# A change to a kernel

A Trainium2 kernel in raw Bass. Each change is traced through the code before it is run; then its result is given, and at the end why.

## The inputs

From the reference program:

~~~python
kernel_name = 'mk_sandwich_d1_jaxref_r4_bc5a52'
~~~

The reference program's inputs, by name, type and shape:

~~~text
L0_attn_x: float32 [8, 512, 512]
L0_attn_Wq: float32 [512, 512]
L0_attn_bq: float32 [512]
L0_attn_Wk: float32 [128, 512]
L0_attn_bk: float32 [128]
L0_attn_Wv: float32 [128, 512]
L0_attn_bv: float32 [128]
L0_attn_Wo: float32 [512, 512]
L0_attn_bo: float32 [512]
L0_ffn_wa: float32 [512, 16]
L0_ffn_rg: float32 [16, 512, 256]
L0_ffn_rgb: float32 [16, 256]
L0_ffn_rw1: float32 [16, 512, 256]
L0_ffn_rb1: float32 [16, 256]
L0_ffn_rw2: float32 [16, 256, 512]
L0_ffn_rb2: float32 [16, 512]
L0_ffn_sg: float32 [2, 512, 256]
L0_ffn_sgb: float32 [2, 256]
L0_ffn_sw1: float32 [2, 512, 256]
L0_ffn_sb1: float32 [2, 256]
L0_ffn_sw2: float32 [2, 256, 512]
L0_ffn_sb2: float32 [2, 512]
~~~

## The kernel

This version passes the check below. Parts that the changes do not touch are left out, as marked.

~~~python
import numpy as np
import concourse.bass as bass
from concourse import mybir
from contextlib import ExitStack
from itertools import islice
F32 = mybir.dt.float32
F32R = mybir.dt.float32r
BF16 = mybir.dt.bfloat16
I32 = mybir.dt.int32
ALU = mybir.AluOpType
ACT = mybir.ActivationFunctionType
AX = mybir.AxisListType
B, T, D = 8, 512, 512
NQ, NKV, HD, GROUP = 16, 4, 32, 4
E, F, SH = 16, 256, 2
NT = B * T // 128
NS = 2 * NT + E - 1
NSLOT = 7
XW = 516
EPS = 1e-5
SCALE = float(HD) ** -0.5
class Engine:
    def __init__(self, sem):
        self.sem, self.count, self.seen, self.todo = sem, 0, {}, []
    def __call__(self, fn, *waits, signal=True):
        self.wait(*waits)
        if not signal:
            self.todo.append(fn)
            return None
        self.count += 1
        self.todo.append(lambda e, s=self.sem: fn(e).then_inc(s, 1))
        return (self.sem, self.count)
    def wait(self, *waits):
        for sem, value in waits:
            if self.seen.get(id(sem), 0) < value:
                self.seen[id(sem)] = value
                self.todo.append(lambda e, s=sem, v=value: e.wait_ge(s, v))
    def dma(self, stream, fn, *waits):
        self.wait(*waits)
        self.todo.append(lambda e, s=stream.sem: fn(e).then_inc(s, 16))
        stream.count += 16
        return (stream.sem, stream.count)
    def run(self, e):
        for fn in self.todo:
            fn(e)
class Stream:
    def __init__(self, sem):
        self.sem, self.count = sem, 0
    def all(self):
        return (self.sem, self.count)
class Slots:
    def __init__(self, n):
        self.n, self.at, self.free, self.busy = n, -1, [[] for _ in range(n)], [False] * n
    def take(self):
        self.at += 1
        while self.busy[self.at % self.n]:
            assert not all(self.busy)
            self.at += 1
        i = self.at % self.n
        self.busy[i] = True
        return i
    def done(self, i, tokens):
        self.free[i], self.busy[i] = tokens, False
def interleave(*threads):
    live = [[g, w, 0.0] for g, w in threads]
    while live:
        for t in list(live):
            t[2] += t[1]
            while t[2] >= 1.0:
                t[2] -= 1.0
                try:
                    next(t[0])
                except StopIteration:
                    live.remove(t)
                    break
def program(nc, x, wq, bq, wk, bk, wv, bv, wo, bo, wa, w1, b1, w2, b2, rb, trig, trigk, sel, out):
    XT = nc.dram_tensor("xt_scratch", [NT, 128, 1024], F32, kind="Internal").ap()
    XN = nc.dram_tensor("xn_scratch", [NT, 128, D], F32, kind="Internal").ap()
    X1 = nc.dram_tensor("x1_scratch", [NT, 128, D], F32, kind="Internal").ap()
    XS = nc.dram_tensor("xs_scratch", [NS * 128, XW], F32, kind="Internal").ap()
    YT = nc.dram_tensor("yt_scratch", [2 * NT * 128 + NS * 128, D], F32, kind="Internal").ap()
    x_t = x.rearrange("b (i p) d -> (b i) p d", p=128)
    out_t = out.rearrange("b (i p) d -> (b i) p d", p=128)
    ctx = ExitStack()
    with ctx:
        def sem(name):
            return ctx.enter_context(nc.semaphore(name))
        pe, act, dve, pool, sp = (Engine(sem(n)) for n in ("s_pe", "s_act", "s_dve", "s_pool", "s_sp"))
        bank = [ctx.enter_context(nc.psum_tensor(f"bank{i}", [128, 512], F32)) for i in range(8)]
        oh = ctx.enter_context(nc.sbuf_tensor("oh", [128, 2, NT, E], BF16))
        pw = ctx.enter_context(nc.sbuf_tensor("pw", [128, 2, NT], F32))
        iw = ctx.enter_context(nc.sbuf_tensor("iw", [128, 4, E], F32))
        ident = ctx.enter_context(nc.sbuf_tensor("ident", [128, 128], F32))
        ones = ctx.enter_context(nc.sbuf_tensor("ones", [2, 128], F32R))
        mhalf = ctx.enter_context(nc.sbuf_tensor("mhalf", [128, 4], F32))
        def here():
            return -(-nc.sbuf_base // 32) * 32
# ... lines 98 to 101 left out
        t_iw = pool(lambda e: e.iota(iw[:, :, :], pattern=[[0, 4], [-1, E]], base=E, channel_multiplier=0,
                                     allow_small_or_imprecise_dtypes=True))
        def split(src, hi, lo, w, hi_free=()):
            th = act(lambda e: e.activation(hi, src, ACT.Copy), *w, *hi_free)
            tl = dve(lambda e: e.tensor_tensor(lo, src, hi, ALU.subtract), th)
            return th, tl
        actx = ExitStack()
        with actx:
            def sb(name, shape, dt=F32):
                return actx.enter_context(nc.sbuf_tensor(name, shape, dt))
            low = here()
            wq_s = sb("wq_s", [128, 2, 4, 512], F32R)
            wk_s = sb("wk_s", [128, 2, 4, 128], F32R)
# ... lines 115 to 121 left out
            st = sb("st", [128, 4, 512], F32R)
            mid = here()
            Qs = sb("Qs", [97, 16, 512], F32R)
            Ks = sb("Ks", [97, 2, 4, 512], F32R)
            Vs = sb("Vs", [128, 2, 4, 4, 33])
            NP = 5
            P = sb("P", [128, NP, 512])
# ... lines 129 to 134 left out
            bv_s = sb("bv_s", [2, 128], F32R)
            bst = sb("bst", [128, 4, 6])
            mv = sb("mv", [128, 4, 2])
            ve = sb("ve", [128, 4])
            rs = sb("rs", [128, 4])
            high = here()
            wo_s = sb("wo_s", [128, 2, 4, 512], F32R)
            wa_s = sb("wa_s", [128, 2, 4, E], F32R)
            bo_s = sb("bo_s", [2, 512], F32R)
            sel_s = sb("sel_s", [48, 4, 128], F32R)
            yT = sb("yT", [128, 2, 4, 512])
            den = sb("den", [16, 2, 512])
            rc = sb("rc", [48, 512], F32R)
            ynr = sb("ynr", [128, 2, 512], F32R)
            af = sb("af", [128, 4, E])
            kk = sb("kk", [128, 4, E])
            rr = sb("rr", [128, 4, 1])
            pp = sb("pp", [128, 2, 4, 1])
            zero = sb("zero", [128, XW // 4])
            bst2 = sb("bst2", [128, 6])
            mv2 = sb("mv2", [128, 2])
            ve2 = sb("ve2", [128, 1])
            rs2 = sb("rs2", [128, 1])
            xr = sb("xr", [128, 512])
            x1 = sb("x1", [128, 512])
            xn = yn = sb("xn", [128, 512])
            xt2 = ynr
            d_x = Stream(sem("d_x"))
            x_first = sp.dma(d_x, lambda e: e.dma_start(xin[:, :, :], x[0].rearrange("(i p) d -> p i d", p=128)))
            ld = [Stream(sem(f"ld{i}")) for i in range(8)]
            flat = yT[:, :, :, :].rearrange("p a b c -> p a (b c)")
            pf = P[:, :, :].rearrange("p a b -> p (a b)")
            for dst, src in ((bq_s[:, :], bq), (bk_s[:, :], bk), (cs[:, :, :], trig), (ck[:, :, :], trigk)):
                t_c = sp.dma(ld[0], lambda e, d=dst, s=src: e.dma_start(d, s))
            def load_split(n, a, dst, src):
                tl = sp.dma(ld[n], lambda e: e.dma_start(a, src))
                th = act(lambda e: e.activation(dst(0), a, ACT.Copy), tl)
                return dve(lambda e: e.tensor_tensor(dst(1), a, dst(0), ALU.subtract), th)
            load_split(1, pf[:, 0:512], lambda h: wv_s[:, h, :, :].rearrange("p a b -> p (a b)"), wv)
            load_split(2, pf[:, 512:1024], lambda h: wk_s[:, h, :, :].rearrange("p a b -> p (a b)"), wk)
            load_split(3, flat[:, 0, :], lambda h: wq_s[:, h, :, :].rearrange("p a b -> p (a b)"), wq)
            load_split(4, flat[:, 1, :], lambda h: wo_s[:, h, :, :].rearrange("p a b -> p (a b)"), wo)
            load_split(5, pf[:, 1024:1024 + 4 * E], lambda h: wa_s[:, h, :, :].rearrange("p a b -> p (a b)"), wa)
            for m, (dst, src, n) in enumerate(((bv_s, bv, 128), (bo_s, bo, 512))):
                a, q = x1[0:2, 0:n], xr[0:2, 0:n]
                row = rc[0:2, 0:n]
                w = [t3] if m else []
                tl = sp.dma(ld[6], lambda e, a=a, s=src: e.dma_start(a, s), *w)
                th = act(lambda e, a=a, r=row: e.activation(r, a, ACT.Copy), tl, *w)
                t1 = dve(lambda e, a=a, r=row, q=q: e.tensor_tensor(q, a, r, ALU.subtract), th)
                t2 = act(lambda e, d=dst, q=q: e.activation(d[0:2, :], q, ACT.Copy), t1)
                t3 = act(lambda e, d=dst, r=row: e.activation(d[0:1, :], r[0:1, :], ACT.Copy), t2)
            tl = sp.dma(ld[7], lambda e: e.dma_start(xn[0:48, :], sel))
            t_w = act(lambda e: e.activation(sel_s[:, :, :].rearrange("p a b -> p (a b)"), xn[0:48, :], ACT.Copy), tl)
            t_rc0 = dve(lambda e: e.memset(rc[:, :].bitcast(F32), 0.0), t_w, (dve.sem, dve.count))
            t_ones = dve(lambda e: e.memset(ones[:, :].bitcast(F32), 1.0))
            t_v1 = dve(lambda e: e.memset(Vs[:, :, :, :, 32:33], 1.0))
# ... lines 192 to 195 left out
            t_zero = pool(lambda e: e.memset(zero[:, :], 0.0))
            setup = [t_c, t_w, t_rc0, t_ones, t_v1, t_km, t_id, t_mh]
            m_bank = bank[2:5]
            G = Slots(2)
            M = Slots(3)
            U = Slots(2)
            Y = Slots(1)
            PS = Slots(NP)
            YR = Slots(2)
            d_q = [Stream(sem(f"d_q{i}")) for i in range(2)]
            d_k = [Stream(sem(f"d_k{i}")) for i in range(2)]
            d_m = [Stream(sem(f"d_m{i}")) for i in range(2)]
            d_y = [Stream(sem(f"d_y{i}")) for i in range(2)]
            d_xr = Stream(sem("d_xr"))
            d_st = [Stream(sem(f"d_st{i}")) for i in range(B)]
            xin_free = []
            xT_free, st_free, rp_free = [], [], []
            q_free = [[], [], [], []]
            k_free, v_free = [[], []], [[], []]
            mx_free, mT_free = [[], []], [[], []]
            yT_free, den_free = [[], []], [[], []]
            q_ok, k_ok, v_ok, m_ok, y_ok = {}, {}, {}, {}, {}
            xT_ok = {}
            def products(ps, n, lhs, rhs, waits, first=True, last_=True):
                tok = None
                for k in range(n):
                    for j, (a, b_) in enumerate(((0, 0), (0, 1), (1, 0))):
                        s, e_ = first and k == 0 and j == 0, last_ and k == n - 1 and j == 2
                        tok = pe(lambda e, l=lhs(a, k), r=rhs(b_, k), s=s, z=e_: e.matmul(ps, l, r, start=s, stop=z),
                                 *waits, signal=e_)
                        waits = ()
                return tok
            def prep(b):
                t_l = x_first if b == 0 else sp.dma(
                    d_x, lambda e: e.dma_start(xin[:, :, :], x[b].rearrange("(i p) d -> p i d", p=128)), *xin_free)
                yield
                for i in range(4):
                    t_b = dve(lambda e, i=i, bst=bst: e.bn_stats(bst[:, i, :], xin[:, i, :]), t_l)
                for i in range(4):
                    t_m = dve(lambda e, i=i, mv=mv, bst=bst: e.bn_aggr(mv[:, i, :], bst[:, i, :]), t_b)
                yield
                t_v = pool(lambda e, ve=ve, mv=mv: e.tensor_scalar(ve[:, :], mv[:, :, 1], EPS, None, ALU.add), t_m)
                t_r = pool(lambda e, rs=rs, ve=ve: e.tensor_tensor(rs[:, :], ve[:, :], mhalf[:, :], ALU.pow), t_v, t_mh)
                yield
                t_n = [dve(lambda e, i=i, mv=mv, rs=rs: e.tensor_scalar(xin[:, i, :], xin[:, i, :], mv[:, i, 0:1], rs[:, i:i + 1],
                                                          ALU.subtract, ALU.mult), t_r) for i in range(4)]
                yield
                oks = []
                for i in range(4):
                    g = G.take()
                    ps = bank[g]
                    for k in range(4):
                        t_p = pe(lambda e, i=i, k=k, ps=ps: e.transpose(ps[:, k * 128:(k + 1) * 128],
                                                                 xin[:, i, k * 128:(k + 1) * 128], ident[:, :]),
                                 t_n[i], *G.free[g], *setup, signal=k == 3)
                    v = ps[:, :].rearrange("p (k t) -> p k t", k=4)
                    th, tl = split(v, xT[:, 0, :, i * 128:(i + 1) * 128], xT[:, 1, :, i * 128:(i + 1) * 128], [t_p], xT_free)
# ... lines 253 to 280 left out
            def rope_a(pa, ra, ba, tab, n, t_p):
                o = slice(0, n)
                for j in range(2):
                    t = dve(lambda e, j=j: e.scalar_tensor_tensor(rp[o, j, :], pa[ra, :], ba, tab[ra, j, :], ALU.add, ALU.mult),
                            t_p, *rp_free)
                return t
            def rope_b(pb, rb_, bb, tab, n, t_p):
                o = slice(0, n)
                t = None
                for j in range(2):
                    w = [t] if t else []
                    t1 = dve(lambda e, j=j: e.scalar_tensor_tensor(tmp[o, :], pb[rb_, :], bb, tab[rb_, 1 - j, :],
                                                                 ALU.add, ALU.mult), t_p, *w)
                    t = dve(lambda e, j=j: e.tensor_tensor(rp[o, j, :], rp[o, j, :], tmp[o, :],
                                                           ALU.add if j else ALU.subtract), t1)
                return t1, t
# ... lines 297 to 339 left out
            def maxima(b, g):
                kb, mb = b % 2, g % 2
                later = []
                def reduce(m, parts, t_p):
                    for h, i, at in parts:
                        n = 128 * (i + 1)
                        o = 4 * (h % 4) + i
                        t_m = dve(lambda e, at=at, o=o, n=n: e.tensor_tensor_reduce(
                            out=m_bank[m][:, at:at + n], in0=m_bank[m][:, at:at + n], in1=msk[:, 512 - n:512], scale=1.0,
                            scalar=-3e38, op0=ALU.add, op1=ALU.max, accum_out=mx[:, mb, o:o + 1]),
                            t_p, t_msk, *mx_free[mb])
                    M.done(m, [t_m])
                    return t_m
# ... lines 353 to 368 left out
                q = M.take()
                t_p = pe(lambda e: e.transpose(m_bank[q][0:16, 0:128], mx[:, mb, :], ident[:, :]), t_m, *M.free[q])
                t_c = act(lambda e: e.activation(mT[:, mb, :], m_bank[q][0:16, 0:128], ACT.Copy), t_p, *mT_free[mb])
                M.done(q, [t_c])
                mx_free[mb] = [t_p]
# ... lines 374 to 378 left out
            def value(h, pieces, over, b, g):
                kb = yb = b % 2
                y = Y.take()
                ps = bank[7]
                toks = []
                for j, (kc, p, at, t_a) in enumerate(pieces):
                    n = 512 - 128 * kc
                    toks.append((p, pe(lambda e, kc=kc, p=p, at=at, n=n, j=j: e.matmul(
                        ps[0:33, kc * 128:512], Vs[:, kb, kc, g, :], P[:, p, at:at + n], start=j == 0, stop=j == 3),
                        t_a, v_ok[b], *Y.free[y])))
                for p in over:
                    PS.done(p, [toks[-1][1]])
                r = YR.take()
                t_c = act(lambda e, r=r: e.activation(yraw[:, r, :], ps[0:33, :], ACT.Copy), toks[-1][1], *YR.free[r])
                Y.done(y, [t_c])
                hh = h % 4
                sp.dma(d_y[r], lambda e, r=r, hh=hh: e.dma_start(yT[32 * hh:32 * hh + 32, yb, g, :], yraw[0:32, r, :]),
                       t_c, *yT_free[yb])
                t = sp.dma(d_y[r], lambda e, r=r, h=h: e.dma_start(den[h:h + 1, yb, :], yraw[32:33, r, :]),
                           t_c, *den_free[yb])
                YR.done(r, [t])
                if h % 4 == 3:
                    q_free[g] = [toks[-1][1]]
                    if g == 3:
                        k_free[kb], v_free[kb] = [toks[-1][1]], [toks[-1][1]]
                        y_ok[b] = [d.all() for d in d_y]
                yield
            def heads(b, g):
                kb, yb = b % 2, b % 2
                def unit(parts, diag):
                    m, p = U.take(), PS.take()
                    for h, kc, at in parts:
                        n = 512 - 128 * kc
                        t_p = pe(lambda e, m=m, h=h, kc=kc, at=at, n=n: e.matmul(
                            bank[5 + m][:, at:at + n], Ks[0:97, kb, g, kc * 128:(kc + 1) * 128],
                            Qs[0:97, h, kc * 128:512], start=True, stop=True),
                            q_ok[b, g // 2], k_ok[b], m_ok[b, g], *U.free[m])
                    t_e = act(lambda e, m=m, p=p: e.activation(P[:, p, :], bank[5 + m][:, :], ACT.Exp, scale=SCALE),
                              t_p, *PS.free[p])
                    U.done(m, [t_e])
                    if len(diag) == 1:
                        v, pat = P[:, p, 0:128], [[1, 128]]
                    else:
                        st_ = diag[1]
                        v = bass_strided(P, p, st_)
                        pat = [[0, 2], [1, 128]]
                    t_a = pool(lambda e, v=v, pat=pat: e.affine_select(out=v, in_=v, compare_op=ALU.is_ge, fill=0.0, base=0,
                                                                     pattern=pat, channel_multiplier=-1), t_e)
                    return p, t_a
                def bass_strided(P_, p, step):
                    if step == 256:
                        return P_[:, p, :].rearrange("p (a b) -> p a b", a=2)[:, :, 0:128]
                    return P_[:, p, :].rearrange("p (a b) -> p a b", a=4)[:, 0:4:3, :]
                for p in range(2):
                    h0, h1 = 4 * g + 2 * p, 4 * g + 2 * p + 1
                    p0, t0 = unit([(h0, 0, 0)], [0])
                    yield
                    p1, t1 = unit([(h0, 1, 0), (h0, 3, 384)], [0, 384])
                    yield
                    if carry:
                        for _ in value(*carry.pop()):
                            yield
                    p2, t2 = unit([(h0, 2, 0), (h1, 2, 256)], [0, 256])
                    yield
                    p3, t3 = unit([(h1, 0, 0)], [0])
                    yield
                    for _ in value(h0, [(0, p0, 0, t0), (1, p1, 0, t1), (2, p2, 0, t2), (3, p1, 384, t1)], [p0, p1], b, g):
                        yield
                    p4, t4 = unit([(h1, 1, 0), (h1, 3, 384)], [0, 384])
                    yield
                    carry.append((h1, [(0, p3, 0, t3), (1, p4, 0, t4), (2, p2, 256, t2), (3, p4, 384, t4)], [p2, p3, p4], b, g))
            af_free = []
            def bc(a):
                return a.to_broadcast([128, 4, E])
            rc_free = []
            tail_free = {"xr": [t3], "x1": [t3], "xn": [t_w], "xt": []}
            def tail(b):
                yb = b % 2
                while b not in y_ok:
                    yield
                for j in range(4):
                    c_ = slice(128 * j, 128 * j + 128)
                    t_r = dve(lambda e, c_=c_: e.reciprocal(den[:, yb, c_], den[:, yb, c_]), *y_ok[b])
                    yield
                t_h = act(lambda e: e.activation(rc[0:16, :], den[:, yb, :], ACT.Copy), t_r, *rc_free)
                t_l = dve(lambda e: e.tensor_tensor(rc[32:48, :], den[:, yb, :], rc[0:16, :], ALU.subtract), t_h)
                den_free[yb] = [t_l]
                yield
                yield
                for i in range(4):
                    t = 4 * b + i
                    tk = slice(i * 128, (i + 1) * 128)
                    t_x = sp.dma(d_xr, lambda e, t=t: e.dma_start(xr[:, :], x_t[t]), *tail_free["xr"])
                    g = G.take()
                    for q in range(4):
                        t_p = pe(lambda e, q=q, g=g, tk=tk: e.matmul(bank[g][:, q * 128:(q + 1) * 128], sel_s[:, q, :], rc[:, tk],
                                                         start=True, stop=True), t_l, *G.free[g], signal=q == 3)
                    t_rb_ = t_p
                    t_y = dve(lambda e, g=g, tk=tk: e.tensor_tensor(yn[:, :].rearrange("p (q t) -> p q t", q=4), yT[:, yb, :, tk],
                                                        bank[g][:, :].rearrange("p (q t) -> p q t", q=4), ALU.mult), t_p, *tail_free["xn"])
                    G.done(g, [t_y])
                    th = act(lambda e: e.activation(ynr[:, 0, :], yn[:, :], ACT.Copy), t_y, *tail_free["xt"])
                    yield
                    tl = dve(lambda e: e.tensor_tensor(ynr[:, 1, :], yn[:, :], ynr[:, 0, :], ALU.subtract), th)
                    yield
                    g = G.take()
                    ps = bank[g]
                    products(ps[:, :], 4, lambda a, k: ynr[:, a, k * 128:(k + 1) * 128], lambda a, k: wo_s[:, a, k, :],
                             [tl, *G.free[g]], last_=False)
                    t_p = pe(lambda e, ps=ps: e.matmul(ps[:, :], ones[0:2, :], bo_s[0:2, :], start=False, stop=True))
                    yield
                    t_b = dve(lambda e, ps=ps: e.bn_stats(bst2[:, :], ps[:, :]), t_p)
                    t_m = dve(lambda e: e.bn_aggr(mv2[:, :], bst2[:, :]), t_b)
                    t_v = pool(lambda e: e.tensor_scalar(ve2[:, :], mv2[:, 1:2], EPS, None, ALU.add), t_m)
                    t_r = pool(lambda e: e.tensor_tensor(rs2[:, :], ve2[:, :], mhalf[:, 0:1], ALU.pow), t_v)
                    yield
                    t_z = dve(lambda e, ps=ps: e.tensor_scalar(x1[:, :], ps[:, :], mv2[:, 0:1], rs2[:, 0:1],
                                                               ALU.subtract, ALU.mult), t_r, *tail_free["x1"])
                    G.done(g, [t_z])
                    t_z = dve(lambda e: e.tensor_tensor(x1[:, :], x1[:, :], xr[:, :], ALU.add), t_z, t_x)
                    tail_free["xr"] = [t_z]
                    s1 = sp.dma(d_st[b], lambda e, t=t: e.dma_start(X1[t], x1[:, :]), t_z)
                    t_b = dve(lambda e: e.bn_stats(bst2[:, :], x1[:, :]), t_z)
                    t_m = dve(lambda e: e.bn_aggr(mv2[:, :], bst2[:, :]), t_b)
                    t_v = pool(lambda e: e.tensor_scalar(ve2[:, :], mv2[:, 1:2], EPS, None, ALU.add), t_m)
                    t_r = pool(lambda e: e.tensor_tensor(rs2[:, :], ve2[:, :], mhalf[:, 0:1], ALU.pow), t_v)
                    yield
                    t_n = dve(lambda e: e.tensor_scalar(xn[:, :], x1[:, :], mv2[:, 0:1], rs2[:, 0:1],
                                                        ALU.subtract, ALU.mult), t_r, *tail_free["xn"])
                    s2 = sp.dma(d_st[b], lambda e, t=t: e.dma_start(XN[t], xn[:, :]), t_n)
                    tail_free["x1"] = [t_n, s2]
                    yield
                    g = G.take()
                    ps = bank[g]
                    for k in range(4):
                        t_p = pe(lambda e, k=k, ps=ps: e.transpose(ps[:, k * 128:(k + 1) * 128], xn[:, k * 128:(k + 1) * 128],
                                                            ident[:, :]), t_n, *G.free[g], signal=k == 3)
                    th, tl = split(ps[:, :], xt2[:, 0, :], xt2[:, 1, :], [t_p], tail_free["xt"])
                    G.done(g, [th, tl])
                    s3 = sp.dma(d_st[b], lambda e, t=t: e.dma_start(XT[t], xt2[:, :, :].bitcast(F32).rearrange("p a b -> p (a b)")), tl)
                    tail_free["xn"] = [t_p, s3]
                    yield
                    yield
                    g = G.take()
                    t_p = products(bank[g][:, 0:E], 4, lambda a, k: xt2[:, a, k * 128:(k + 1) * 128],
                                   lambda a, k: wa_s[:, a, k, :], [tl, *G.free[g]])
                    t_g = act(lambda e, g=g, i=i: e.activation(af[:, i, :], bank[g][:, 0:E], ACT.Exp, scale=-1.0),
                              t_p, *af_free)
                    G.done(g, [t_g])
                    tail_free["xt"] = [t_p, s3]
                    yield
                yT_free[yb] = [t_y]
                rc_free[:] = [t_rb_]
                yield
                bt = slice(4 * b, 4 * b + 4)
                t = dve(lambda e: e.tensor_scalar(af[:, :, :], af[:, :, :], 1.0, None, ALU.add), t_g)
                t = dve(lambda e: e.reciprocal(af[:, :, :], af[:, :, :]), t)
                for n in range(2):
                    t = dve(lambda e, n=n: e.tensor_reduce(pp[:, n, :, :], af[:, :, :], AX.X, ALU.max), t)
                    t = dve(lambda e, n=n: e.tensor_tensor(kk[:, :, :], af[:, :, :], bc(pp[:, n, :, :]), ALU.is_equal), t)
                    t = dve(lambda e: e.tensor_tensor(kk[:, :, :], kk[:, :, :], iw[:, :, :], ALU.mult), t, t_iw)
                    t = dve(lambda e: e.tensor_reduce(rr[:, :, :], kk[:, :, :], AX.X, ALU.max), t)
                    t = dve(lambda e: e.tensor_tensor(kk[:, :, :], iw[:, :, :], bc(rr[:, :, :]), ALU.is_equal), t)
                    t = dve(lambda e, n=n: e.tensor_copy(oh[:, n, bt, :], kk[:, :, :]), t)
                    if n == 0:
                        t = dve(lambda e: e.scalar_tensor_tensor(
                            af[:, :, :].rearrange("p a b -> p (a b)"), kk[:, :, :].rearrange("p a b -> p (a b)"), -4.0,
                            af[:, :, :].rearrange("p a b -> p (a b)"), ALU.mult, ALU.add), t)
                    yield
                af_free[:] = [t]
                t = dve(lambda e: e.tensor_tensor(rr[:, :, :], pp[:, 0, :, :], pp[:, 1, :, :], ALU.add), t)
                t = dve(lambda e: e.reciprocal(rr[:, :, :], rr[:, :, :]), t)
                for n in range(2):
                    t = dve(lambda e, n=n: e.tensor_tensor(pp[:, n, :, :], pp[:, n, :, :], rr[:, :, :], ALU.mult), t)
                    t = dve(lambda e, n=n: e.tensor_copy(pw[:, n, bt], pp[:, n, :, 0]), t)
                af_free[:] = [t]
                n0, n1 = NS * b // B, NS * (b + 1) // B
                for n in range(n0, n1):
                    sp.dma(d_st[b], lambda e, n=n: e.dma_start(
                        XS[128 * n:128 * n + 128, :].rearrange("p (a c) -> p a c", a=4),
                        zero[:, :].rearrange("p (o c) -> p o c", o=1).to_broadcast([128, 4, XW // 4])), t_zero)
                yield
            def chain(*gens):
                for g in gens:
                    yield from g
            def schedule(b, g):
                side = []
# ... lines 566 to 577 left out
                return side
            wst = nc.alloc_sbuf_tensor_at("wst", [128, 3072], F32, offset=low)
            ws = nc.alloc_sbuf_tensor_at("ws", [128, SH, 2, 3072], F32R, offset=low + 12288)
            assert low + 12288 + SH * 24576 <= mid
            d_w = Stream(sem("d_w"))
            w_free, w_ok = [], []
            def early():
                w_free[:] = [xT_free[0], rp_free[0], st_free[0], xin_free[0], d_x.all()]
                for x_ in range(SH):
                    t0 = sp.dma(d_w, lambda e, x_=x_: e.dma_start(wst[:, 0:2048], w1[x_]), *w_free)
                    t0 = sp.dma(d_w, lambda e, x_=x_: e.dma_start(wst[:, 2048:3072], w2[x_]))
                    yield
                    for j in range(6):
                        c_ = slice(512 * j, 512 * (j + 1))
                        th = act(lambda e, x_=x_, c_=c_: e.activation(ws[:, x_, 0, c_], wst[:, c_], ACT.Copy), t0, *(w_free if j == 0 else ()))
                        yield
                        tl = dve(lambda e, x_=x_, c_=c_: e.tensor_tensor(ws[:, x_, 1, c_], wst[:, c_], ws[:, x_, 0, c_], ALU.subtract), th)
                        yield
                    w_free[:] = [tl]
                w_ok.append(tl)
            tails = None
            interleave((chain(prep(0), proj(0, 0), maxima(0, 0)), 1))
            for b in range(B):
                if b:
                    tails = tail(b - 1)
                for g in range(4):
                    side = schedule(b, g)
                    if tails is not None:
                        n = 13
                        side.append((islice(tails, n), n))
                    if b == B - 1 and g == 1:
                        weights = early()
                    if b == B - 1 and g >= 1:
                        side.append((islice(weights, 12), 12))
                    interleave((heads(b, g), 1), *[(q, n / 14) for q, n in side])
                if tails is not None:
                    interleave((tails, 1))
            interleave((value(*carry.pop()), 1))
            interleave((tail(B - 1), 1), (weights, 1))
            attention_done = [(pe.sem, pe.count), (act.sem, act.count), (dve.sem, dve.count), (pool.sem, pool.count),
                              *[d.all() for d in d_st]] + [d.all() for d in d_y]
        fctx = ExitStack()
        with fctx:
            def sb(name, shape, dt=F32):
                return fctx.enter_context(nc.sbuf_tensor(name, shape, dt))
            assert here() == low
            taken = sb("taken", [128, 5 * 3072])
            assert here() == low + 5 * 12288
            wr = sb("wr", [128, 3, 3072])
            ring = nc.alloc_sbuf_tensor_at("ring", [128, NSLOT, 3072], F32, offset=low + 12288)
            acc = sb("acc", [128, NT, 512])
            comb = sb("comb", [128, NT, E])
            bs = sb("bs", [2, SH, 1024], F32R)
            rb_s = sb("rb_s", [48, 512], F32R)
            b2r = sb("b2r", [16, 512])
            xg = nc.alloc_sbuf_tensor_at("xg", [128, 2, 1024], F32, offset=here())
            xt = sb("xt", [128, 2, 1024], F32R)
            xs = sb("xs", [128, 2, 2, XW])
            gl = sb("gl", [128, 2, 256])
            hb = sb("hb", [128, 2, 256])
            hr = nc.alloc_sbuf_tensor_at("hr", [128, 2, 2, 256], F32, offset=here())
            hT = sb("hT", [128, 2, 2, 256], F32R)
            cT = sb("cT", [16, 2, 128])
            pos = sb("pos", [128, 2, NT], I32)
            tab = sb("tab", [1, 3, 80], I32)
# ... lines 643 to 653 left out
            GU, TR, OU = Slots(3), Slots(2), Slots(3)
            bw = wst[0:2, 0:1024]
            for x_ in range(SH):
                t0 = sp.dma(d_w, lambda e, x_=x_: e.dma_start(bw[:, 0:512], b1[x_]), *w_free)
                t0 = sp.dma(d_w, lambda e, x_=x_: e.dma_start(bw[:, 512:1024], b2[x_]))
                th = act(lambda e, x_=x_: e.activation(bs[:, x_, :], bw, ACT.Copy), t0)
                tb = dve(lambda e, x_=x_: e.tensor_tensor(wst[0:2, 1024:2048], bw, bs[:, x_, :], ALU.subtract), th)
                tb = act(lambda e, x_=x_: e.activation(bs[:, x_, :], wst[0:2, 1024:2048], ACT.Copy), tb)
                tb = act(lambda e, x_=x_: e.activation(bs[0:1, x_, :], bw[0:1, :], ACT.Copy), tb)
                w_free = [tb]
            w_ok.append(tb)
            t0 = sp.dma(d_w, lambda e: e.dma_start(wst[0:48, 0:512], rb), *w_free)
            t0 = sp.dma(d_w, lambda e: e.dma_start(b2r[:, :], b2[SH:SH + E, 0, :]), *start)
            th = act(lambda e: e.activation(rb_s[:, :], wst[0:48, 0:512], ACT.Copy), t0)
            tb = dve(lambda e: e.tensor_tensor(wst[32:48, 512:1024], wst[32:48, 0:512], rb_s[32:48, :], ALU.subtract), th)
            t_rb = act(lambda e: e.activation(rb_s[32:48, :], wst[32:48, 512:1024], ACT.Copy), tb)
            def prods(ps, n, lhs, rhs, waits, first=True):
                for k in range(n):
                    for j, (a, b_) in enumerate(((0, 0), (0, 1), (1, 0))):
                        pe(lambda e, l=lhs(a, k), r=rhs(b_, k), s=(first and k == 0 and j == 0): e.matmul(
                            ps, l, r, start=s, stop=False), *waits, signal=False)
                        waits = ()
            def pwb(n):
                return pw[:, n, :].rearrange("p (t o) -> p t o", o=1).to_broadcast([128, NT, E])
            cmb2 = wr[:, 2, 0:NT * E].rearrange("p (t e) -> p t e", e=E)
            t = dve(lambda e: e.tensor_tensor(comb[:, :, :], oh[:, 0, :, :], pwb(0), ALU.mult), *start)
            t = dve(lambda e: e.tensor_tensor(cmb2[:, :, :], oh[:, 1, :, :], pwb(1), ALU.mult), *start)
            t_comb = dve(lambda e: e.tensor_tensor(comb[:, :, :], comb[:, :, :], cmb2[:, :, :], ALU.add), t)
            t_wi = pool(lambda e: e.iota(wd[:, :, :, 1], pattern=[[NT * 128, 2], [128, NT]], base=1, channel_multiplier=1,
                                         allow_small_or_imprecise_dtypes=True), *start)
            t_own = pool(lambda e: e.iota(own[:, :], pattern=[[128, 80]], base=2 * NT * 128 + 1, channel_multiplier=1,
                                          allow_small_or_imprecise_dtypes=True), *start)
            t_wd = dve(lambda e: e.tensor_copy(wd[:, :, :, 0], pw[:, :, :]), *start)
            rt = {}
            def router():
# ... lines 689 to 697 left out
                t_io = pool(lambda e: e.iota(io[:, 0:512], pattern=[[0, E], [128, 32]], base=0, channel_multiplier=0,
                                             allow_small_or_imprecise_dtypes=True), *start)
                t_pi = pool(lambda e: e.iota(pidx[0:16, :], pattern=[[0, 1]], base=0, channel_multiplier=1,
                                             allow_small_or_imprecise_dtypes=True), t_io)
                t_pj = pool(lambda e: e.iota(pidx[32:48, :], pattern=[[0, 1]], base=0, channel_multiplier=1,
                                             allow_small_or_imprecise_dtypes=True), t_pi)
                t_m = dve(lambda e: e.tensor_tensor(mb, oh[:, 0, :, :].rearrange("p t e -> p (t e)"),
                                                    oh[:, 1, :, :].rearrange("p t e -> p (t e)"), ALU.add), *start)
                g0 = GU.take()
                t_r = pe(lambda e: e.matmul(bank[g0][:, :], upper[:, :], mb, start=True, stop=True), t_m, t_u, *start)
                g1 = GU.take()
                t_c = pe(lambda e: e.matmul(bank[g1][:, :], one_b[:, :], mb, start=True, stop=True), t_o)
# ... lines 710 to 794 left out
            def load(t):
                if t < NT:
                    s = t % 2
                    xt_ok[t] = sp.dma(d_xt[s], lambda e: e.dma_start(xt[:, s, :].bitcast(F32), XT[t]), *xt_free[s])
            def load_rows(t):
                if t < NT:
                    s = t % 2
                    for n in range(2):
                        xs_ok[t] = sp.dma(d_xs[s], lambda e, n=n: e.dma_start(xs[:, s, n, 0:512], XN[t]), *xs_free[s])
            def turn(n, t_h):
                q = n % 2
                r = TR.take()
                for k in range(2):
                    t_p = pe(lambda e, k=k: e.transpose(bank[3 + r][:, k * 128:(k + 1) * 128], hb[:, q, k * 128:(k + 1) * 128],
                                                   ident[:, :]), t_h, *TR.free[r], signal=k == 1)
                state["hb"][q] = [t_p]
                th = act(lambda e: e.activation(hT[:, q, 0, :], bank[3 + r][:, 0:256], ACT.Copy), t_p, *state["hT"][q])
                tl = dve(lambda e: e.tensor_tensor(hT[:, q, 1, :], bank[3 + r][:, 0:256], hT[:, q, 0, :], ALU.subtract), th)
                TR.done(r, [tl])
                return tl
            def shared():
# ... lines 816 to 819 left out
                N = SH * NT
# ... lines 821 to 913 left out
                def go(e):
                    ex = e.value_load(tab[0:1, 0, j:j + 1], min_val=0, max_val=E - 1)
                    sl = e.value_load(tab[0:1, 1, j:j + 1], min_val=0, max_val=NSLOT - 1)
                    fl = e.value_load(tab[0:1, 2, j:j + 1], min_val=0, max_val=1)
                    go.v = (ex, sl, fl)
                    return e.dma_start(ring[:, bass.ds(sl, 1), 0:2048], w1[bass.ds(ex + SH, 1)], cond=fl)
                def go2(e):
                    ex, sl, fl = go.v
                    go.v = None
                    return e.dma_start(ring[:, bass.ds(sl, 1), 2048:3072], w2[bass.ds(ex + SH, 1)], cond=fl)
# ... lines 924 to 926 left out
            def fetch_x(j):
                if j >= NS:
                    return
                s = j % 4
                xr_ok[j] = sp.dma(d_xr2[s], lambda e: e.dma_start(xr3[:, s, :], XS[128 * j:128 * j + 128, :]),
                                  *xr_free[s], *moved)
# ... lines 933 to 961 left out
                    def getreg(e, n=n):
                        reg[n] = e.value_load(tab[0:1, 1, n:n + 1], min_val=0, max_val=NSLOT - 1)
# ... lines 964 to 1018 left out
            NF = 4
# ... lines 1020 to 1025 left out
            def fetch(t):
                if t < NT:
                    s = t % NF
                    in_ok[t] = [sp.dma(d_z[2][s], lambda e: e.dma_start(zx[:, s, 2, :], X1[t]), *z_free[s])]
                    for k in range(2):
                        in_ok[t].append(sp.dma(d_z[k][s], lambda e, k=k: e.dma_start(zx[:, s, k, :], YT_t[k, t]), *stored))
# ... lines 1032 to 1059 left out
        def _(e):
            sp.run(e)
        @block.scalar
        def _(e):
            act.run(e)
        @block.vector
        def _(e):
            dve.run(e)
        @block.gpsimd
        def _(e):
            pool.run(e)
        @block.tensor
        def _(e):
            pe.run(e)
def kernel(**inputs):
# ... lines 1075 to 1077 left out
    A = "L0_attn_"
    S = "L0_ffn_"
    def halves(w, heads):
        return w.reshape((heads, 2, 16) + w.shape[1:])
    def chunks(w):
        return np.ascontiguousarray(w.reshape(-1, 128, w.shape[-1]).transpose(1, 0, 2).reshape(128, -1))
# ... lines 1084 to 1087 left out
    th = (np.float32(10000.0) ** (np.float32(-2.0) * np.arange(16, dtype=np.float32) / np.float32(32))).astype(np.float32)
# ... lines 1089 to 1094 left out
    def two(v):
        return np.ascontiguousarray(np.broadcast_to(v[..., None, :], v.shape[:-1] + (2, v.shape[-1])))
# ... lines 1097 to 1103 left out
    ins = {
# ... lines 1105 to 1109 left out
        "trig": np.repeat(cs, 8, axis=0), "trigk": np.tile(np.repeat(cs, 4, axis=0), (2, 1, 1)), "sel": sel.reshape(48, 512),
# ... lines 1111 to 1113 left out
    for name, v in ins.items():
        v = np.ascontiguousarray(v)
        arrays["in_" + name] = v
        args.append(nc.dram_tensor("in_" + name, v.shape, mybir.dt.from_np(v.dtype), kind="ExternalInput").ap())
    args.append(nc.dram_tensor("out_0", (B, T, D), mybir.dt.float32, kind="ExternalOutput").ap())
# ... lines 1119 to 1122 left out
~~~

## The check

Each version is built for the chip and then run in the instruction-level simulator with its race detector on. The run must end, and the outputs must be finite and agree with the reference within bounds. A version can fail by a data race, a semaphore race, a deadlock, NaN or inf, wrong values, a read of memory that it has not written, or a refusal by the build. The simulator fills memory that was never written with NaN and refuses most reads of bytes that still belong to an earlier tile. The race detector takes semaphore waits and drains, with what follows from them, as order. Queue order serves between TensorE's matmuls and transposes, except in the row-tile case below; on another engine it does not order a compute instruction's write after an earlier compute instruction's read, whatever the distance. It also counts as data races, when nothing orders them, two engines on one PSUM bank and 32-partition quadrant, reads included; two matmuls from different row tiles of one tiling mode into one bank and quadrant; and two Pool instructions in which different Q7 cores both read or both write the same 16 partitions, the cores being counted from each operand's start partition. A wait on an engine's compute instruction covers its earlier compute instructions. Most reads of SBUF or PSUM bytes last written under another tensor's name are refused, padding included.

## Change 1, to the kernel above

~~~diff
--- before.py
+++ after.py
@@ -2,7 +2,7 @@
 import concourse.bass as bass
 from concourse import mybir
 from contextlib import ExitStack
-from itertools import islice
+from itertools import islice, zip_longest
 F32 = mybir.dt.float32
 F32R = mybir.dt.float32r
 BF16 = mybir.dt.bfloat16
@@ -157,8 +157,13 @@
             rs2 = sb("rs2", [128, 1])
             xr = sb("xr", [128, 512])
             x1 = sb("x1", [128, 512])
-            xn = yn = sb("xn", [128, 512])
-            xt2 = ynr
+            xn = sb("xn", [128, 512])
+            bst5, mv5, ve5, rs5 = (sb(n, [128, w]) for n, w in (("bst5", 6), ("mv5", 2), ("ve5", 1), ("rs5", 1)))
+            at = low + 5 * 12288
+            xr_b, x1_b, xn_b = (nc.alloc_sbuf_tensor_at(n, [128, 512], F32, offset=at + 2048 * k)
+                                for k, n in enumerate(("xr_b", "x1_b", "xn_b")))
+            ynr_b = nc.alloc_sbuf_tensor_at("ynr_b", [128, 2, 512], F32R, offset=at + 6144)
+            assert at + 10240 <= mid
             d_x = Stream(sem("d_x"))
             x_first = sp.dma(d_x, lambda e: e.dma_start(xin[:, :, :], x[0].rearrange("(i p) d -> p i d", p=128)))
             ld = [Stream(sem(f"ld{i}")) for i in range(8)]
@@ -451,7 +456,11 @@
             def bc(a):
                 return a.to_broadcast([128, 4, E])
             rc_free = []
-            tail_free = {"xr": [t3], "x1": [t3], "xn": [t_w], "xt": []}
+            R0 = {"slots": G, "banks": bank[0:2], "xr": xr, "x1": x1, "xn": xn, "ynr": ynr, "bst": bst2, "mv": mv2,
+                  "ve": ve2, "rs": rs2, "d_xr": d_xr, "free": {"xr": [t3], "x1": [t3], "xn": [t_w], "xt": []}}
+            R1 = {"slots": M, "banks": m_bank, "xr": xr_b, "x1": x1_b, "xn": xn_b, "ynr": ynr_b, "bst": bst5, "mv": mv5,
+                  "ve": ve5, "rs": rs5, "d_xr": Stream(sem("d_xr_b")), "free": {}}
+            rc_ok, t_gs = {}, []
             def tail(b):
                 yb = b % 2
                 while b not in y_ok:
@@ -463,26 +472,41 @@
                 t_h = act(lambda e: e.activation(rc[0:16, :], den[:, yb, :], ACT.Copy), t_r, *rc_free)
                 t_l = dve(lambda e: e.tensor_tensor(rc[32:48, :], den[:, yb, :], rc[0:16, :], ALU.subtract), t_h)
                 den_free[yb] = [t_l]
-                yield
-                yield
-                for i in range(4):
+                rc_ok[b] = t_l
+                yield
+                yield
+                if b < B - 1:
+                    yield from tiles(b, range(4), R0)
+                else:
+                    for _ in tandem(tiles(b, (0, 2), R0), tiles(b, (1, 3), R1)):
+                        yield
+                yield from choose(b)
+            def tandem(*gens):
+                for _ in zip_longest(*gens):
+                    yield
+            def tiles(b, which, R):
+                yb = b % 2
+                G, banks, free = R["slots"], R["banks"], R["free"]
+                xr, x1, xn, ynr, bst2, mv2, ve2, rs2 = (R[k] for k in ("xr", "x1", "xn", "ynr", "bst", "mv", "ve", "rs"))
+                yn, xt2 = xn, ynr
+                for i in which:
                     t = 4 * b + i
                     tk = slice(i * 128, (i + 1) * 128)
-                    t_x = sp.dma(d_xr, lambda e, t=t: e.dma_start(xr[:, :], x_t[t]), *tail_free["xr"])
+                    t_x = sp.dma(R["d_xr"], lambda e, t=t: e.dma_start(xr[:, :], x_t[t]), *free["xr"])
                     g = G.take()
                     for q in range(4):
-                        t_p = pe(lambda e, q=q, g=g, tk=tk: e.matmul(bank[g][:, q * 128:(q + 1) * 128], sel_s[:, q, :], rc[:, tk],
-                                                         start=True, stop=True), t_l, *G.free[g], signal=q == 3)
+                        t_p = pe(lambda e, q=q, g=g, tk=tk: e.matmul(banks[g][:, q * 128:(q + 1) * 128], sel_s[:, q, :], rc[:, tk],
+                                                         start=True, stop=True), rc_ok[b], *G.free[g], signal=q == 3)
                     t_rb_ = t_p
                     t_y = dve(lambda e, g=g, tk=tk: e.tensor_tensor(yn[:, :].rearrange("p (q t) -> p q t", q=4), yT[:, yb, :, tk],
-                                                        bank[g][:, :].rearrange("p (q t) -> p q t", q=4), ALU.mult), t_p, *tail_free["xn"])
+                                                        banks[g][:, :].rearrange("p (q t) -> p q t", q=4), ALU.mult), t_p, *free["xn"])
                     G.done(g, [t_y])
-                    th = act(lambda e: e.activation(ynr[:, 0, :], yn[:, :], ACT.Copy), t_y, *tail_free["xt"])
+                    th = act(lambda e: e.activation(ynr[:, 0, :], yn[:, :], ACT.Copy), t_y, *free["xt"])
                     yield
                     tl = dve(lambda e: e.tensor_tensor(ynr[:, 1, :], yn[:, :], ynr[:, 0, :], ALU.subtract), th)
                     yield
                     g = G.take()
-                    ps = bank[g]
+                    ps = banks[g]
                     products(ps[:, :], 4, lambda a, k: ynr[:, a, k * 128:(k + 1) * 128], lambda a, k: wo_s[:, a, k, :],
                              [tl, *G.free[g]], last_=False)
                     t_p = pe(lambda e, ps=ps: e.matmul(ps[:, :], ones[0:2, :], bo_s[0:2, :], start=False, stop=True))
@@ -493,10 +517,10 @@
                     t_r = pool(lambda e: e.tensor_tensor(rs2[:, :], ve2[:, :], mhalf[:, 0:1], ALU.pow), t_v)
                     yield
                     t_z = dve(lambda e, ps=ps: e.tensor_scalar(x1[:, :], ps[:, :], mv2[:, 0:1], rs2[:, 0:1],
-                                                               ALU.subtract, ALU.mult), t_r, *tail_free["x1"])
+                                                               ALU.subtract, ALU.mult), t_r, *free["x1"])
                     G.done(g, [t_z])
                     t_z = dve(lambda e: e.tensor_tensor(x1[:, :], x1[:, :], xr[:, :], ALU.add), t_z, t_x)
-                    tail_free["xr"] = [t_z]
+                    free["xr"] = [t_z]
                     s1 = sp.dma(d_st[b], lambda e, t=t: e.dma_start(X1[t], x1[:, :]), t_z)
                     t_b = dve(lambda e: e.bn_stats(bst2[:, :], x1[:, :]), t_z)
                     t_m = dve(lambda e: e.bn_aggr(mv2[:, :], bst2[:, :]), t_b)
@@ -504,34 +528,36 @@
                     t_r = pool(lambda e: e.tensor_tensor(rs2[:, :], ve2[:, :], mhalf[:, 0:1], ALU.pow), t_v)
                     yield
                     t_n = dve(lambda e: e.tensor_scalar(xn[:, :], x1[:, :], mv2[:, 0:1], rs2[:, 0:1],
-                                                        ALU.subtract, ALU.mult), t_r, *tail_free["xn"])
+                                                        ALU.subtract, ALU.mult), t_r, *free["xn"])
                     s2 = sp.dma(d_st[b], lambda e, t=t: e.dma_start(XN[t], xn[:, :]), t_n)
-                    tail_free["x1"] = [t_n, s2]
+                    free["x1"] = [t_n, s2]
                     yield
                     g = G.take()
-                    ps = bank[g]
+                    ps = banks[g]
                     for k in range(4):
                         t_p = pe(lambda e, k=k, ps=ps: e.transpose(ps[:, k * 128:(k + 1) * 128], xn[:, k * 128:(k + 1) * 128],
                                                             ident[:, :]), t_n, *G.free[g], signal=k == 3)
-                    th, tl = split(ps[:, :], xt2[:, 0, :], xt2[:, 1, :], [t_p], tail_free["xt"])
+                    th, tl = split(ps[:, :], xt2[:, 0, :], xt2[:, 1, :], [t_p], free["xt"])
                     G.done(g, [th, tl])
                     s3 = sp.dma(d_st[b], lambda e, t=t: e.dma_start(XT[t], xt2[:, :, :].bitcast(F32).rearrange("p a b -> p (a b)")), tl)
-                    tail_free["xn"] = [t_p, s3]
+                    free["xn"] = [t_p, s3]
                     yield
                     yield
                     g = G.take()
-                    t_p = products(bank[g][:, 0:E], 4, lambda a, k: xt2[:, a, k * 128:(k + 1) * 128],
+                    t_p = products(banks[g][:, 0:E], 4, lambda a, k: xt2[:, a, k * 128:(k + 1) * 128],
                                    lambda a, k: wa_s[:, a, k, :], [tl, *G.free[g]])
-                    t_g = act(lambda e, g=g, i=i: e.activation(af[:, i, :], bank[g][:, 0:E], ACT.Exp, scale=-1.0),
+                    t_g = act(lambda e, g=g, i=i: e.activation(af[:, i, :], banks[g][:, 0:E], ACT.Exp, scale=-1.0),
                               t_p, *af_free)
                     G.done(g, [t_g])
-                    tail_free["xt"] = [t_p, s3]
-                    yield
-                yT_free[yb] = [t_y]
-                rc_free[:] = [t_rb_]
-                yield
+                    free["xt"] = [t_p, s3]
+                    yield
+                    t_gs[:] = [t_g]
+                    yT_free[yb] = [t_y]
+                    rc_free[:] = [t_rb_]
+                yield
+            def choose(b):
                 bt = slice(4 * b, 4 * b + 4)
-                t = dve(lambda e: e.tensor_scalar(af[:, :, :], af[:, :, :], 1.0, None, ALU.add), t_g)
+                t = dve(lambda e: e.tensor_scalar(af[:, :, :], af[:, :, :], 1.0, None, ALU.add), *t_gs)
                 t = dve(lambda e: e.reciprocal(af[:, :, :], af[:, :, :]), t)
                 for n in range(2):
                     t = dve(lambda e, n=n: e.tensor_reduce(pp[:, n, :, :], af[:, :, :], AX.X, ALU.max), t)
@@ -613,6 +639,8 @@
                 if tails is not None:
                     interleave((tails, 1))
             interleave((value(*carry.pop()), 1))
+            for k in ("xr", "x1", "xn", "xt"):
+                R1["free"][k] = [xT_free[0], rp_free[0], st_free[0], xin_free[0], d_x.all()]
             interleave((tail(B - 1), 1), (weights, 1))
             attention_done = [(pe.sem, pe.count), (act.sem, act.count), (dve.sem, dve.count), (pool.sem, pool.count),
                               *[d.all() for d in d_st]] + [d.all() for d in d_y]
~~~

### Trace

1. The diff, hunk by hunk.
 - The import gains `zip_longest`.
 - Aliases `yn` and `xt2` go. Small tiles `bst5, mv5, ve5, rs5` are added, and `xr_b, x1_b, xn_b, ynr_b` are placed at `low + 5 * 12288`.
 - `tail_free` becomes sets R0 (slots G, banks 0-1) and R1 (slots M, banks 2-4, new stream `d_xr_b`).
 - `tail` stores `rc_ok[b]`, then runs `tiles` once for b < 7, or in tandem on (0,2) and (1,3) for b = 7, and then `choose`.
 - The tile body uses the set's names. `t_gs`, `yT_free` and `rc_free` are set per tile.
 - Before the last tail, `R1["free"]` gets five tokens.

2. Does the placement clear `wst` and `ws`? `wst` covers low to low+12288. `ws` runs 2*24576 = 49152 bytes more, to low+61440. The new block starts at low+61440: xr_b at +0, x1_b at +2048, xn_b at +4096, ynr_b at +6144 to +10240. There is no overlap with `early()`, which may run beside the last tail.

3. Does `assert at + 10240 <= mid` hold, which needs mid >= low+71680? Printed sizes are wq_s 16384, wk_s 4096 and st 8192. Uses imply wv_s 4096, xin 8192, xT 16384 (two halves, four k, 512 tokens), and rp 4096. They also imply tmp 2048, and cs and ck at 4096 each. The sum is 71680, which meets the assert with equality. Some of these declarations are left out, but their shapes follow from how they are indexed. Bumped small tiles add about 128 bytes. `alloc_sbuf_tensor_at` does not move `here()`: `xg` is placed at `here()` and `xt` is then allocated from the same base.

4. Who used those bytes before? By these sizes they are the end of the low block, chiefly `st` and perhaps part of a rope table. R1's first writes are the xr_b DMA on SP, `t_y` on DVE into xn_b, `th` on ACT into ynr_b, and `t_z` into x1_b. Each waits on the five free tokens. SP has also already waited on `t_c` of the final `value`, for the yraw DMAs. That follows the value matmul, the exp, and score matmuls waiting on `q_ok`, `k_ok` and `m_ok`. R1's `t_p` waits on `rc_ok[7]`, which comes after `y_ok[7]`. So projection, rope and the moves out of `st` precede R1 by waits. The bodies of proj and finish_rope are left out, but their results are consumed through those tokens.

5. Are the new names written before they are read? xr_b comes from its DMA before the add waits on `t_x`. xn_b is written whole by `t_y` before `th` reads it. ynr_b half 0 comes from ACT and half 1 from DVE, before `products` waits on `tl`. x1_b is written by the first `t_z`. bst5, mv5, ve5 and rs5 each have the same producer-to-consumer token as in R0. Later, `wr` covers these bytes. `attention_done` holds the pe, act, dve and pool counts and `d_st` totals, which cover every R1 reader. The definition of `start` is left out.

6. PSUM: can R0 and R1 meet in a bank? R0 takes `bank[0:2]` and R1 takes `m_bank = bank[2:5]`, three slots for three banks. Each generator holds at most one slot, released with the reading instruction's token. M's old readers are `t_m` on DVE and `t_c` on ACT, kept in `M.free` and passed to the first PE write. No score work runs by then. The bias matmul follows `products` with no yield between, so the accumulation group stays whole.

7. Closures: `tiles` binds xr, x1, xn, ynr and the statistics per generator call, so lambdas of one set never see the other's tensors. `G` there is the set's local. `g`, `ps`, `tk`, `t` and `i` are default arguments or are evaluated at once.

8. Does setting `yT_free[yb]` after each tile let a writer in early? During tail(b), the heads of b+1 write the other yb. The carried value of b precedes `y_ok[b]`. tail(b) is drained by `interleave((tails, 1))` before b+2, and by then the token is tile 3's. `rc_free` is read only by the next tail. Neither opens.

9. `t_gs` in tandem: both generators have two trips and equal yields. R0 resumes first and stores tile 2's `t_g`, then R1 stores tile 3's. R1's `t_g` is the later ACT instruction, and a wait on an engine's compute instruction covers its earlier compute instructions. So `choose` sees all four rows of `af`. For b < 7 it is tile 3's token as before, and the yield count is unchanged.

10. Stream `d_st[7]` is now shared by two interleaved generators. Counts: s1 of tile 0 is 16, s1 of tile 1 is 32, s2 are 48 and 64, s3 are 80 and 96. On trip two, DVE's `t_y` for tile 2 waits for 80 and then `t_y` for tile 3 waits for 96. ACT repeats both at `th`. The s2 waits at 48 and 64 are dropped by `seen`. Can the wait for 80 be met by tile 1's XT store, which goes to 96? Both stores come from SP and are in flight together. The Trainium skill's DMA page says two in-flight DMAs sharing a semaphore can satisfy an intermediate count early, so on silicon this is a real weakness.

11. Would the check count it? The unchanged lines give evidence. tail(b) ends with tile 3's s3 at 192 on `d_st[b]`. `choose` then issues nine or ten zero stores on the same stream, waiting only on `t_zero`. tail(b+1) still waits for 192 through `free["xn"]` and `free["xt"]`. No wait orders those zero stores after s3, and that version is accepted. The new pattern has the same form: one issuing queue, cumulative counts. So this step stays a risk and is not closed outright.

12. Later waits on that stream: s1 of tile 2 (112) is issued after `t_z` of tile 2, a DVE instruction behind `t_y` of tile 3, which waited for 96. So 112 cannot feed the waits at 96. `d_xr_b` has one load in flight, because its reuse waits on the add that waited on `t_x`.

13. Statistics reuse: the second `bn_stats` waits on `t_z`, which follows `t_r`, which read `ve`. The next tile's `bn_stats` waits on PE, whose chain passes `free["xn"]` and so `t_n`. Pool instructions of the two sets touch different tiles, and each read of `ve` waits on its writer.

14. Weighing: layout, banks, closures and tokens all hold. The riskiest access is the reuse of xn_b and ynr_b, and of their R0 counterparts, behind shared counts on `d_st[7]`. The s3 token in `free["xn"]` and `free["xt"]` guards it, provided one queue's increments count in order, as the 192 wait suggests. The forecast is a pass, with a semaphore race as the main alternative.

Verdict before the run: it passes the check (chance of passing: 66 in 100).

### Result

The version failed with a semaphore race.

~~~text
SemaphoreRace: DVE (I-11507) waits for semaphore $130 d_st7 >= 80, which can be met by SP (I-1006) (incremented it to 16), SP (I-1008) (incremented it to 32), SP (I-1010) (incremented it to 48), SP (I-1012) (incremented it to 64), SP (I-1014) (incremented it to 80) and also by SP (I-1008) (incremented it to 32), SP (I-1010) (incremented it to 48), SP (I-1012) (incremented it to 64), SP (I-1014) (incremented it to 80), SP (I-1016) (incremented it to 96): on hardware the wait may pass after either.
~~~

## Trying a fix

Step 10 found this fault. DVE (I-11507) is tile 2's `t_y`, waiting for `d_st7 >= 80`. SP (I-1014) is tile 0's XT store; SP (I-1016), tile 1's, can replace SP (I-1006), tile 0's X1 store. R1 needs its own store stream, covered by `attention_done`.

~~~diff
--- before.py
+++ after.py
@@ -213,5 +213,5 @@
             d_y = [Stream(sem(f"d_y{i}")) for i in range(2)]
             d_xr = Stream(sem("d_xr"))
-            d_st = [Stream(sem(f"d_st{i}")) for i in range(B)]
+            d_st = [Stream(sem(f"d_st{i}")) for i in range(B + 1)]
             xin_free = []
             xT_free, st_free, rp_free = [], [], []
@@ -490,4 +490,5 @@
                 xr, x1, xn, ynr, bst2, mv2, ve2, rs2 = (R[k] for k in ("xr", "x1", "xn", "ynr", "bst", "mv", "ve", "rs"))
                 yn, xt2 = xn, ynr
+                d_s = d_st[b if R is R0 else B]
                 for i in which:
                     t = 4 * b + i
@@ -522,5 +523,5 @@
                     t_z = dve(lambda e: e.tensor_tensor(x1[:, :], x1[:, :], xr[:, :], ALU.add), t_z, t_x)
                     free["xr"] = [t_z]
-                    s1 = sp.dma(d_st[b], lambda e, t=t: e.dma_start(X1[t], x1[:, :]), t_z)
+                    s1 = sp.dma(d_s, lambda e, t=t: e.dma_start(X1[t], x1[:, :]), t_z)
                     t_b = dve(lambda e: e.bn_stats(bst2[:, :], x1[:, :]), t_z)
                     t_m = dve(lambda e: e.bn_aggr(mv2[:, :], bst2[:, :]), t_b)
@@ -530,5 +531,5 @@
                     t_n = dve(lambda e: e.tensor_scalar(xn[:, :], x1[:, :], mv2[:, 0:1], rs2[:, 0:1],
                                                         ALU.subtract, ALU.mult), t_r, *free["xn"])
-                    s2 = sp.dma(d_st[b], lambda e, t=t: e.dma_start(XN[t], xn[:, :]), t_n)
+                    s2 = sp.dma(d_s, lambda e, t=t: e.dma_start(XN[t], xn[:, :]), t_n)
                     free["x1"] = [t_n, s2]
                     yield
@@ -540,5 +541,5 @@
                     th, tl = split(ps[:, :], xt2[:, 0, :], xt2[:, 1, :], [t_p], free["xt"])
                     G.done(g, [th, tl])
-                    s3 = sp.dma(d_st[b], lambda e, t=t: e.dma_start(XT[t], xt2[:, :, :].bitcast(F32).rearrange("p a b -> p (a b)")), tl)
+                    s3 = sp.dma(d_s, lambda e, t=t: e.dma_start(XT[t], xt2[:, :, :].bitcast(F32).rearrange("p a b -> p (a b)")), tl)
                     free["xn"] = [t_p, s3]
                     yield
~~~

Each set's first tile now ends at 48 on its own stream, and its next store follows the DVE and ACT waits for 48, so no other increment can meet them. `attention_done` iterates `d_st` and takes in the ninth stream. The zero stores come after both sets' last intermediate waits. One more semaphore is used. The main remaining risk is a data race on the reused low bytes, whose former users are partly left out. Chance of passing: 82 in 100.

The patched version passed the check.

The pass confirms that separate store streams remove the reported race, and that the reuse of the low bytes draws no complaint; nothing was run on a chip. The patch cures the fault and adds no wait within the tandem tail, which stays, at the price of one semaphore. For earlier batches, the zero stores still share `d_st[b]` with the 192 that the next tail awaits.

## Why change 1 failed

The Trainium skill's DMA page decides the case: completions are not FIFO per issuing engine, and two DMAs in flight on one semaphore can satisfy an intermediate count early.

In the passing kernel the stores ran tile by tile. The next tile's s1 came after `t_y` had waited for all three earlier stores, so 48 needed every one. In tandem, on a chip, `t_y` and `th` may overwrite `xn` and `ynr` while stores still read them (not run).

The trace in hindsight. Step 10 asked the right question, "Can the wait for 80 be met by tile 1's XT store", and cited the right rule. Step 11 weakened it by an analogy, that the new pattern "has the same form" as the zero stores behind 192, and step 14 rested on "provided one queue's increments count in order", which the DMA page denies. Counting would have settled it: six increments can be queued before DVE's wait, five are needed, and no wait puts the completion of tile 0's s1 before the issue of tile 1's s3.

The 192 pattern proves nothing about the chip. The printed lines issue the zero stores on `d_st[b]` with a wait on `t_zero` alone, and the patched version leaves that unchanged for earlier batches. Why the checker stays silent there is not shown. Step 12's ordering of 112 after 96 holds.

To carry over. When a serial loop is split into interleaved generators that keep one DMA semaphore, count at each intermediate wait the increments already issued or issuable; if they exceed the awaited count, check that a wait orders every needed one before the surplus, or that what follows from the waiting engine's earlier waits already proves every needed one complete. Acceptance of a similar pattern elsewhere does not close the question.
